# Splitting the first bf16 part of the gate tiles between ScalarE and VectorE

A Trainium2 kernel in raw Bass, reviewed for correctness before it was run.

## The reference

~~~python
import numpy as np
import jax
import jax.numpy as jnp
def _softmax(x, axis=-1):
    return jax.nn.softmax(x, axis=axis)
def _gelu(x):
    return jax.nn.gelu(x, approximate=True)
def _silu(x):
    return jax.nn.silu(x)
def _sigmoid(x):
    return jax.nn.sigmoid(x)
def _layernorm(x, axis=-1, eps=1e-05):
    m = jnp.mean(x, axis=axis, keepdims=True)
    v = jnp.var(x, axis=axis, keepdims=True)
    return (x - m) / jnp.sqrt(v + eps)
def _scatter_add(tgt, idx, src, axis=0):
    return tgt.at[idx].add(src)
def _segment_sum(src, seg, n):
    return jax.ops.segment_sum(src, seg, n)
kernel_name = 'mk_seq_postln_d1_jaxref_r8_77414c'
def setup_inputs(seed: int=0):
    np.random.seed(seed)
    _w = jnp.asarray
    def _L0_attn_setup():
        import math
        import jax, jax.numpy as jnp
        import numpy as np
        EMBED_DIM = 128
        NUM_HEADS = 16
        HEAD_DIM = EMBED_DIM // NUM_HEADS
        def _xavier(key, fan_in, fan_out):
            lim = math.sqrt(6.0 / (fan_in + fan_out))
            return jax.random.uniform(key, (fan_out, fan_in), jnp.float32, -lim, lim)
        key = jax.random.key(seed)
        kx, kq, kk, kv, ko = jax.random.split(key, 5)
        B, L = (4, 256)
        x = jax.random.normal(kx, (B, L, EMBED_DIM), jnp.float32)
        return {'x': x, 'wq': _xavier(kq, EMBED_DIM, EMBED_DIM), 'bq': jnp.zeros((EMBED_DIM,), jnp.float32), 'wk': _xavier(kk, EMBED_DIM, EMBED_DIM), 'bk': jnp.zeros((EMBED_DIM,), jnp.float32), 'wv': _xavier(kv, EMBED_DIM, EMBED_DIM), 'bv': jnp.zeros((EMBED_DIM,), jnp.float32), 'wo': _xavier(ko, EMBED_DIM, EMBED_DIM), 'bo': jnp.zeros((EMBED_DIM,), jnp.float32)}
    _L0_attn_in = _L0_attn_setup()
    def _L0_ffn_setup():
        import jax, jax.numpy as jnp
        import numpy as np
        D_IN, D_HID = (128, 512)
        def _ternary(key, shape):
            return jax.random.randint(key, shape, -1, 2).astype(jnp.float32)
        def _tlin(x, w, s):
            return jnp.einsum('bsi,oi->bso', x, w) * s
        key = jax.random.key(seed)
        ks = jax.random.split(key, 12)
        inv = lambda fan: 1.0 / np.sqrt(fan).astype(np.float32)
        return {'x': jax.random.normal(ks[0], (4, 256, D_IN), dtype=jnp.float32), 'w1_w': _ternary(ks[1], (D_HID, D_IN)), 'w1_s': jax.random.uniform(ks[2], (D_HID,), dtype=jnp.float32) * inv(D_IN), 'w2_w': _ternary(ks[3], (D_HID, D_IN)), 'w2_s': jax.random.uniform(ks[4], (D_HID,), dtype=jnp.float32) * inv(D_IN), 'h1_w': _ternary(ks[5], (D_HID, D_HID)), 'h1_s': jax.random.uniform(ks[6], (D_HID,), dtype=jnp.float32) * inv(D_HID), 'h2_w': _ternary(ks[7], (D_HID, D_HID)), 'h2_s': jax.random.uniform(ks[8], (D_HID,), dtype=jnp.float32) * inv(D_HID), 'w3_w': _ternary(ks[9], (D_IN, D_HID)), 'w3_s': jax.random.uniform(ks[10], (D_IN,), dtype=jnp.float32) * inv(D_HID)}
    _L0_ffn_in = _L0_ffn_setup()
    _d = {'L0_attn_x': _L0_attn_in['x'], 'L0_attn_wq': _L0_attn_in['wq'], 'L0_attn_bq': _L0_attn_in['bq'], 'L0_attn_wk': _L0_attn_in['wk'], 'L0_attn_bk': _L0_attn_in['bk'], 'L0_attn_wv': _L0_attn_in['wv'], 'L0_attn_bv': _L0_attn_in['bv'], 'L0_attn_wo': _L0_attn_in['wo'], 'L0_attn_bo': _L0_attn_in['bo'], 'L0_ffn_w1_w': _L0_ffn_in['w1_w'], 'L0_ffn_w1_s': _L0_ffn_in['w1_s'], 'L0_ffn_w2_w': _L0_ffn_in['w2_w'], 'L0_ffn_w2_s': _L0_ffn_in['w2_s'], 'L0_ffn_h1_w': _L0_ffn_in['h1_w'], 'L0_ffn_h1_s': _L0_ffn_in['h1_s'], 'L0_ffn_h2_w': _L0_ffn_in['h2_w'], 'L0_ffn_h2_s': _L0_ffn_in['h2_s'], 'L0_ffn_w3_w': _L0_ffn_in['w3_w'], 'L0_ffn_w3_s': _L0_ffn_in['w3_s']}
    _x0 = _d['L0_attn_x']
    _d['L0_attn_x'] = jax.random.normal(jax.random.fold_in(jax.random.key(seed), 1), (2, 1024, 128), dtype=_x0.dtype)
    del _x0
    return _d
def reference(L0_attn_x, L0_attn_wq, L0_attn_bq, L0_attn_wk, L0_attn_bk, L0_attn_wv, L0_attn_bv, L0_attn_wo, L0_attn_bo, L0_ffn_w1_w, L0_ffn_w1_s, L0_ffn_w2_w, L0_ffn_w2_s, L0_ffn_h1_w, L0_ffn_h1_s, L0_ffn_h2_w, L0_ffn_h2_s, L0_ffn_w3_w, L0_ffn_w3_s):
    def _L0_attn_ref(x, wq, bq, wk, bk, wv, bv, wo, bo):
        import math
        import jax, jax.numpy as jnp
        import numpy as np
        EMBED_DIM = 128
        NUM_HEADS = 16
        HEAD_DIM = EMBED_DIM // NUM_HEADS
        def _xavier(key, fan_in, fan_out):
            lim = math.sqrt(6.0 / (fan_in + fan_out))
            return jax.random.uniform(key, (fan_out, fan_in), jnp.float32, -lim, lim)
        B, L, D = x.shape
        H, Dh = (NUM_HEADS, HEAD_DIM)
        def proj(w, b):
            return (jnp.einsum('bld,ed->ble', x, w) + b).reshape(B, L, H, Dh).transpose(0, 2, 1, 3)
        q, k, v = (proj(wq, bq), proj(wk, bk), proj(wv, bv))
        scale = 1.0 / math.sqrt(H)
        scores = jnp.einsum('bhqd,bhkd->bhqk', q, k) * scale
        attn = jax.nn.softmax(scores, axis=-1)
        out = jnp.einsum('bhqk,bhkd->bhqd', attn, v)
        out = out.transpose(0, 2, 1, 3).reshape(B, L, D)
        return jnp.einsum('bld,ed->ble', out, wo) + bo
    def _L0_ffn_ref(x, w1_w, w1_s, w2_w, w2_s, h1_w, h1_s, h2_w, h2_s, w3_w, w3_s):
        import jax, jax.numpy as jnp
        import numpy as np
        D_IN, D_HID = (128, 512)
        def _ternary(key, shape):
            return jax.random.randint(key, shape, -1, 2).astype(jnp.float32)
        def _tlin(x, w, s):
            return jnp.einsum('bsi,oi->bso', x, w) * s
        h = jax.nn.silu(_tlin(x, w1_w, w1_s)) * _tlin(x, w2_w, w2_s)
        h = jax.nn.gelu(_tlin(h, h1_w, h1_s), approximate=False)
        h = jax.nn.gelu(_tlin(h, h2_w, h2_s), approximate=False)
        return _tlin(h, w3_w, w3_s)
    x = L0_attn_x
    x = _layernorm(x + _L0_attn_ref(x, L0_attn_wq, L0_attn_bq, L0_attn_wk, L0_attn_bk, L0_attn_wv, L0_attn_bv, L0_attn_wo, L0_attn_bo), axis=-1)
    x = _layernorm(x + _L0_ffn_ref(x, L0_ffn_w1_w, L0_ffn_w1_s, L0_ffn_w2_w, L0_ffn_w2_s, L0_ffn_h1_w, L0_ffn_h1_s, L0_ffn_h2_w, L0_ffn_h2_s, L0_ffn_w3_w, L0_ffn_w3_s), axis=-1)
    return x
_drawn_inputs = setup_inputs
def setup_inputs(seed=0):
    import zlib
    import numpy as np
    out = dict(_drawn_inputs(seed))
    spreads = {'L0_attn_bq': (0.0, 0.8),
     'L0_attn_bk': (0.0, 0.8),
     'L0_attn_bv': (0.0, 0.1),
     'L0_attn_bo': (0.0, 0.1)}
    factors = {'L0_ffn_w1_w': 8.0,
     'L0_ffn_w1_s': 8.0,
     'L0_ffn_w2_w': 8.0,
     'L0_ffn_w2_s': 8.0,
     'L0_ffn_h1_w': 8.0,
     'L0_ffn_h1_s': 8.0,
     'L0_ffn_h2_w': 8.0,
     'L0_ffn_h2_s': 8.0,
     'L0_ffn_w3_w': 8.0,
     'L0_ffn_w3_s': 8.0}
    for name, (base, spread) in spreads.items():
        noise = np.random.default_rng([zlib.crc32(name.encode()), seed]).standard_normal(out[name].shape)
        drawn = base * np.exp(spread * noise) if base else spread * noise
        out[name] = jnp.asarray(drawn.astype(out[name].dtype))
    for name, factor in factors.items():
        out[name] = (out[name] * factor).astype(out[name].dtype)
    return out
~~~

## The kernel before

This version passed the check below.

Parts that the change does not touch are left out, as marked.

~~~python
from contextlib import ExitStack
import concourse.bass as bass
from concourse import mybir
ALU = mybir.AluOpType
ACT = mybir.ActivationFunctionType
AX = mybir.AxisListType
F32 = mybir.dt.float32
BF16 = mybir.dt.bfloat16
P = 128
B, L, D = 2, 1024, 128
H, DH = 16, 8
HID = 512
TOK = B * L
SCALE = 1.0 / H ** 0.5
EPS = 1e-5
C = 512
NC_ = TOK // C
HG = 4
NG = H // HG
G_ALL = B * NG
QC = L // C
U_ALL = G_ALL * QC
KT = L // P
PARTS = 3
ROWS = DH * PARTS * PARTS
MROWS = ROWS + PARTS
QT = C // P
TURNS = HG * QT
LEAD = 7
TSTEP = 5
PER = 4
STEPS = PER * KT
ITERS = U_ALL // PER
LOAD_INC = [16 * (PARTS + 1), 16 * PARTS]
STORE_INC = 16 * PARTS
MROW_INC = 16
MT = HID // P
TILES = C // P
ST_BANK = [0, 1, 7, 1]
MAX_BANK, PV_BANK, T_BANK = 2, 6, 7
JOB_BANKS = [0, 1, 6, 7]
WO_BANK, X1T_BANK, INEXACT_BANK = [2, 3, 6, 7], [5, 4, 6, 7], 4
GATE_BANK, GELU_BANK, W3_BANK = 0, 4, 0
SLICE = {"w1": 0, "w2": 1, "h1": 2, "h2": 2 + MT, "w3": 2 + 2 * MT}
SLICES = 3 + 2 * MT
WINDOWS = (2, 3, 4, 2)
FLAGGED = 8
ORDER = [("gate", 0), ("gate", 1), ("h1", 0), ("h1", 1), ("gate", 2), ("gate", 3)]
ORDER += [("h1", c) for c in (2, 3)] + [("h2", c) for c in range(NC_)]
RING = 4
MOVES = [(0, 0, 8), (1, 0, 6), (1, 6, 7), (1, 7, 8)]
MOVED = [16 * HG * NG, 16 * HG * (NG - 1), 16 * HG, 16 * HG]
PIECES = [(3, 0, 2), (3, 2, 4)]
DVE_JOBS = [0, 1, 2]
JOBS = [("k", 0), ("k", 1), ("q", 0), ("q", 1), ("k", 2), ("k", 3), ("q", 2), ("q", 3)]
def build(nc, xT, x, wqT, wkT, wvT, woT, bq, bk, bv, bo, w1T, w2T, h1T, h2T, w3T,
          w1s, w2s, h1s, h2s, w3s, k_dram, q_dram, den_dram, out):
    with ExitStack() as ctx:
        def sb(name, shape, dt=F32):
            return ctx.enter_context(nc.sbuf_tensor(name, shape, dt))
        def sem(name):
            return ctx.enter_context(nc.semaphore(name))
        xT_sb = sb("xT_sb", [P, TOK])
        xres = sb("xres", [P, TOK // P, D])
        wq_sb, wk_sb, wv_sb = (sb(f"w{n}_sb", [P, D]) for n in "qkv")
        wo_sb = wq_sb
        w_sb = sb("w_sb", [P, SLICES, HID])
        w_first = sb("w_first", [P, SLICES, HID], BF16)
        w_more = w_sb[:, :, :].rearrange("p n c -> p (n c)").bitcast(BF16)\
            .rearrange("p (n a c) -> p n a c", a=2, c=HID)
        w_left = sb("w_left", [P, HID])
        bq_sb, bk_sb = sb("bq_sb", [P, 1]), sb("bk_sb", [P, 1])
        bv_bc, bo_bc, s3_bc = (sb(n, [P, D]) for n in ("bv_bc", "bo_bc", "s3_bc"))
        s_sb = {n: sb(f"{n}_sb", [P, MT]) for n in ("w1s", "w2s", "h1s", "h2s")}
        ident, ident_bf = sb("ident", [P, P]), sb("ident_bf", [P, P], BF16)
        arena = [sb(f"arena{n}", [P, PARTS * MT * TOK], BF16) for n in range(2)]
        hid = [a[:, :].rearrange("p (i m t) -> p i m t", i=PARTS, m=MT) for a in arena]
        qk = arena[0][:, 0:4 * HG * L]
        qx = qk[:, 0:2 * HG * L].rearrange("p (s c h t) -> p s c h t", s=2, c=QC, h=HG)
        kx = qk[:, 2 * HG * L:4 * HG * L].rearrange("p (s h t) -> p s h t", s=2, h=HG)
        proj = arena[0][:, 4 * HG * L:].bitcast(F32).rearrange("p (n c) -> p n c", c=C)
        attn = arena[1][:, 0:2 * U_ALL * C].bitcast(F32).rearrange("p (u c) -> p u c", c=C)
        probs = arena[1][:, 2 * U_ALL * C:].bitcast(F32).rearrange("p (s h c) -> p s h c", s=2, h=HG)
        prt = sb("prt", [P, 2 * PARTS * TOK], BF16)
        part = {n: prt[:, a * PARTS * TOK:(a + 1) * PARTS * TOK].rearrange("p (i t) -> p i t", i=PARTS)
                for a, n in enumerate("qk")}
        den = prt[:, 0:2 * TOK].bitcast(F32)
        x1T = prt[:, 2 * TOK:5 * TOK].rearrange("p (i t) -> p i t", i=PARTS)
        gate = prt[:, 5 * TOK:6 * TOK].bitcast(F32).rearrange("p (s c) -> p s c", s=2)
        attn_c = xT_sb
        den_c = [sb(f"den_c{n}", [P, 16 * k]) for n, k in enumerate((8, 6, 1, 1))]
# ... lines 92 to 98 left out
        x1 = v_sb[:, :, :, :].rearrange("p g k e -> p (g k e)").rearrange("p (t d) -> p t d", d=D)
        hf = sb("hf", [P, RING, C])
        nonzero = hf[:, :, :].rearrange("p n c -> p (n c)").bitcast(BF16)\
            .rearrange("p (n c) -> p n c", c=HID)
        ones = sb("ones", [P, 1], BF16)
# ... lines 104 to 110 left out
        ps = ctx.enter_context(nc.psum_tensor("ps", [P, 8, C], F32))
        ps_t = ps[:, T_BANK, :].bitcast(BF16)[:, 0:P]
        in_x = [sem(f"in_x{c}") for c in range(NC_)]
        in_k, in_q, in_v = sem("in_k"), sem("in_q"), sem("in_v")
        in_bk, in_bq = sem("in_bk"), sem("in_bq")
# ... lines 116 to 129 left out
        k_out = [sem(f"k_out{b}") for b in range(B)]
        q_out = [sem(f"q_out{c}") for c in range(NC_)]
        rows_in = [[sem(f"rows_in{s}{c}") for c in range(QC)] for s in range(2)]
        v_staged = sem("v_staged")
        max_scores = sem("max_scores")
        max_taken = sem("max_taken")
        msplit_step = sem("msplit_step")
        max_split = sem("max_split")
        max_turned = sem("max_turned")
        max_copied = sem("max_copied")
        mrow_in = [sem(f"mrow_in{s}") for s in range(2)]
        scores = sem("scores")
        exp_done = sem("exp_done")
        pv_done = sem("pv_done")
        unit_out = sem("unit_out")
        moved = [sem(f"moved{n}") for n in range(len(MOVES))]
        den_in = [sem(f"den_in{n}") for n in range(len(MOVES))]
        den_ready = sem("den_ready")
        den_out = sem("den_out")
        den_back = [sem(f"den_back{n}") for n in range(len(MOVES))]
        xres_ready = sem("xres_ready")
        in_w = sem("in_w")
        w_step = sem("w_step")
        flagged = sem("flagged")
        counted = sem("counted")
        inexact_set = sem("inexact_set")
        chunk_normed = sem("chunk_normed")
        wo_done = sem("wo_done")
        z_step = sem("z_step")
        z_ready = sem("z_ready")
        stats_ready = sem("stats_ready")
        var_ready = sem("var_ready")
        pow_step = sem("pow_step")
        rstd_ready = sem("rstd_ready")
        x1_ready = sem("x1_ready")
        x1_turned = sem("x1_turned")
        x1_split = sem("x1_split")
        x1T_ready = sem("x1T_ready")
        tile_mm = sem("tile_mm")
        tile_act = sem("tile_act")
        gated = sem("gated")
        part1 = sem("part1")
        left1 = sem("left1")
        part2 = sem("part2")
        hid_ready = sem("hid_ready")
        last_step = sem("last_step")
        last_ready = sem("last_ready")
        w3_done = sem("w3_done")
        out_ready = sem("out_ready")
        out_in = sem("out_in")
        block = ctx.enter_context(nc.Block())
        @block.sync
        def _(sp):
            xT_c = xT.rearrange("p (c t) -> c p t", c=NC_)
            sp.dma_start(xT_sb[:, 0:C], xT_c[0]).then_inc(in_x[0], 16)
            sp.dma_start(bk_sb[:], bk).then_inc(in_bk, 16)
            sp.dma_start(xT_sb[:, C:2 * C], xT_c[1]).then_inc(in_x[1], 16)
            sp.dma_start(bq_sb[:], bq).then_inc(in_bq, 16)
            sp.dma_start(wv_sb[:], wvT).then_inc(in_v, 16)
            for c in range(2, NC_):
                sp.dma_start(xT_sb[:, c * C:(c + 1) * C], xT_c[c]).then_inc(in_x[c], 16)
            sp.dma_start(bv_bc[:], bv.partition_broadcast(P)).then_inc(in_v, 16)
            def store_k(b, i):
                sp.dma_start(k_dram[i, :, b * NG:(b + 1) * NG].rearrange("d g h t -> (g h) d t"),
                             part["k"][:, i, b * L:(b + 1) * L]).then_inc(k_out[b], 16)
            def store_q(c, i):
                b, qc = c // QC, c % QC
                sp.dma_start(q_dram[i, :, qc, b * NG:(b + 1) * NG].rearrange("d g h t -> (g h) d t"),
                             part["q"][:, i, c * C:(c + 1) * C]).then_inc(q_out[c], 16)
            def load_k(g, slot):
                src = k_dram[:, :, bass.ds(g, 1)].rearrange("j d o h t -> o (j d) (h t)")
                sp.dma_start(kx[0:ROWS, slot].rearrange("r h t -> r (h t)"),
                             src.broadcast_to([PARTS, PARTS * DH, HG * L])).then_inc(rows_in[slot][0], 16)
            def load_q(g, slot, qc):
                for i in range(PARTS):
                    r = slice(DH * PARTS * i, DH * PARTS * (i + 1))
                    src = q_dram[i, :, qc, bass.ds(g, 1)].rearrange("d o h t -> o d (h t)")
                    sp.dma_start(qx[r, slot, qc].rearrange("r h t -> r (h t)"),
                                 src.broadcast_to([PARTS, DH, HG * C])).then_inc(rows_in[slot][qc], 16)
            def load_rows(g, slot):
                load_k(g, slot)
                load_q(g, slot, 0)
# ... lines 212 to 218 left out
            for i in range(PARTS):
                if i == 0:
                    sp.wait_ge(split_act, 2)
                else:
                    sp.wait_ge(split_dve, 4 + i)
                store_k(0, i)
            for i in range(PARTS):
                if i == 0:
                    sp.wait_ge(split_act, 3)
                else:
                    sp.wait_ge(split_dve, 7 + i)
                store_q(0, i)
# ... lines 231 to 282 left out
            def spread(n):
                b, u0, u1 = MOVES[n]
                sp.wait_ge(den_ready, n + 1)
                g0, g1 = u0 // QC, (u1 + QC - 1) // QC
                t0, t1 = (0, L) if u1 - u0 >= QC else (u0 % QC * C, u0 % QC * C + C)
                dram = den_dram[b, :, g0:g1, t0:t1]
                sp.dma_start(dram, den_c[n][:, :]).then_inc(den_out, 16)
# ... lines 290 to 320 left out
            def store(n, c, t0, t1):
                sp.wait_ge(out_ready, n + 1)
                at = bass.ds(c * TILES + t0, t1 - t0)
                sp.dma_start(out_t[:, at, :], xres[:, at, :]).then_inc(out_in, 16)
            with sp.Fori(0, NC_ - 1) as c:
                store(c, c, 0, TILES)
            for n, (c, t0, t1) in enumerate(PIECES):
                store(n + NC_ - 1, c, t0, t1)
            sp.wait_ge(out_in, 16 * (NC_ - 1 + len(PIECES)))
        @block.scalar
        def _(act):
# ... lines 332 to 338 left out
            for n, (name, c) in enumerate(JOBS):
# ... lines 340 to 342 left out
                nc.scalar.activation(proj[:, n, :], ps[:, JOB_BANKS[n % 4], :], ACT.Identity,
                                     bias=(bq_sb if name == "q" else bk_sb)[:, 0:1]).then_inc(proj_ready, 1)
                act.wait_ge(proj_ready, n + 1)
                nc.scalar.activation(part[name][:, 0, c * C:(c + 1) * C], proj[:, n, :],
# ... lines 347 to 356 left out
            def units(i, last):
                for k in range(STEPS):
                    if not (last and k == STEPS - 1):
                        exps(i, k + 1, (0, 1, 2))
                    if k % KT == KT - 1:
                        act.wait_ge(pv_done, i * STEPS + k + 1)
                        nc.scalar.activation(attn_flat[:, bass.ds(i * (PER * C) + k // KT * C, C)],
                                             ps[:, PV_BANK, :], ACT.Copy).then_inc(unit_out, 1)
                    if not (last and k == STEPS - 1):
                        exps(i, k + 1, (3,))
                    if k % KT == TSTEP and not (last and k // KT == PER - 1):
                        copy_max(i, k // KT + 1)
            copy_max(0, 0)
            exps(0, 0)
            with act.Fori(0, ITERS - 1) as i:
                units(i, False)
            units(ITERS - 1, True)
            def first(order, name, c, m):
                at = order * MT + m
                act.wait_ge(tile_mm, at + 1)
                if name == "gate":
                    if c > 0 or m >= 2:
                        act.wait_ge(gated, c * MT + m - 1)
                    nc.scalar.activation(gate[:, m % 2, :], ps[:, GATE_BANK + 2 * (m % 2), :], ACT.Silu,
                                         scale=s_sb["w1s"][:, m:m + 1]).then_inc(tile_act, 1)
                else:
                    act.wait_ge(hid_ready, at - RING + 1)
                    nc.scalar.activation(hf[:, m % RING, :], ps[:, GELU_BANK + m % 2, :], ACT.Gelu,
                                         scale=s_sb[name + "s"][:, m:m + 1]).then_inc(tile_act, 1)
            def second(order, name, c, m):
                if name == "gate":
                    act.wait_ge(gated, c * MT + m + 1)
                else:
                    act.wait_ge(tile_act, order * MT + m + 1)
                nc.scalar.activation(hid[name == "h1"][:, 0, m, bass.ds(c * C, C)], hf[:, m % RING, :],
                                     ACT.Copy).then_inc(part1, 1)
            def third(order, name, c, m):
                act.wait_ge(left1, order * MT + m + 1)
                nc.scalar.activation(hid[name == "h1"][:, 1, m, bass.ds(c * C, C)], hf[:, m % RING, :],
                                     ACT.Copy).then_inc(part2, 1)
            def steps(tiles, arena_from=None):
                for n in range(len(tiles) + 2):
                    if n < len(tiles):
                        if n == arena_from:
                            for k in range(len(MOVES)):
                                act.wait_ge(moved[k], MOVED[k])
                                act.wait_ge(den_in[k], 64)
                        first(*tiles[n])
                    if 0 <= n - 1 < len(tiles):
                        second(*tiles[n - 1])
                    if n >= 2:
                        third(*tiles[n - 2])
                    if n + 1 < len(tiles) and tiles[n + 1][1] != tiles[n][1]:
                        warm(ACT.Silu if tiles[n + 1][1] == "gate" else ACT.Gelu)
            warm(ACT.Silu)
            act.wait_ge(in_ffn, 80)
            steps([(order, name, c, m) for order, (name, c) in enumerate(ORDER[0:6]) for m in range(MT)],
                  ORDER.index(("h1", 0)) * MT)
            warm(ACT.Gelu)
            with act.Fori(2, NC_) as c:
                steps([(c + 4, "h1", c, m) for m in range(MT)])
            with act.Fori(0, NC_ - 1) as c:
                steps([(c + 8, "h2", c, m) for m in range(MT)])
            last = (len(ORDER) - 1, "h2", NC_ - 1)
            for m in range(MT):
                first(*last, m)
                second(*last, m)
                if m > 0:
                    third(*last, m - 1)
        @block.gpsimd
        def _(pool):
            nc.gpsimd.memset(zeros[:], 0.0).then_inc(zeros_set, 1)
            nc.gpsimd.memset(ones[:], 1.0).then_inc(ones_set, 1)
            none = zeros[:, 0:1].broadcast_to([P, C])
            def split(n, steps, done):
                name, c = JOBS[n]
                at = slice(c * C, (c + 1) * C)
                pool.wait_ge(split_act, n + 1)
                nc.gpsimd.tensor_tensor(proj[:, n, :], proj[:, n, :], part[name][:, 0, at],
                                        ALU.subtract).then_inc(steps, 1)
                pool.wait_ge(steps, done + 1)
                nc.gpsimd.tensor_tensor(part[name][:, 1, at], proj[:, n, :], none, ALU.add).then_inc(steps, 1)
                pool.wait_ge(steps, done + 2)
                nc.gpsimd.tensor_tensor(part[name][:, 2, at], proj[:, n, :], part[name][:, 1, at],
                                        ALU.subtract).then_inc(steps, 1)
            nc.gpsimd.memset(ident[:], 1.0).then_inc(ident_ready, 1)
            pool.wait_ge(ident_ready, 1)
            nc.gpsimd.affine_select(out=ident[:], in_=ident[:], compare_op=ALU.is_equal, fill=0.0, base=0,
# ... lines 445 to 480 left out
            split(7, split_pool, 9)
            pool.wait_ge(v_ready, NC_)
            def split_w(n):
                w, first, second, third = w_sb[:, n, :], w_first[:, n, :], w_more[:, n, 0, :], w_more[:, n, 1, :]
# ... lines 485 to 508 left out
            def third_x1(c):
                pool.wait_ge(x1_split, 3 * c + 3)
                nc.gpsimd.tensor_tensor(x1T[:, 2, c * C:(c + 1) * C], xr[:, c % 2, :],
                                        x1T[:, 1, c * C:(c + 1) * C], ALU.subtract).then_inc(x1T_ready, 1)
            def thirds(order, name, c, tiles=MT):
                dst = hid[name == "h1"]
                for m in range(tiles):
                    pool.wait_ge(part2, order * MT + m + 1)
                    nc.gpsimd.tensor_tensor(dst[:, 2, m, bass.ds(c * C, C)], hf[:, m % RING, :],
                                            dst[:, 1, m, bass.ds(c * C, C)], ALU.subtract)\
                      .then_inc(hid_ready, 1)
# ... lines 520 to 532 left out
            for c in (0, 1):
                third_x1(c)
            thirds(0, "gate", 0)
            thirds(1, "gate", 1)
            for c in (2, 3):
                rstds(c, c % 2, TILES)
# ... lines 539 to 541 left out
            thirds(3, "h1", 1)
            thirds(4, "gate", 2)
            thirds(5, "gate", 3)
            with pool.Fori(2, NC_) as c:
                thirds(c + 4, "h1", c)
            thirds(8, "h2", 0)
            for c in range(1, NC_):
                thirds(c + 8, "h2", c, MT if c < NC_ - 1 else MT - 1)
                rstds(c + (NC_ - 1), (c - 1) % 2, TILES)
            for n, (c, t0, t1) in enumerate(PIECES):
                rstds(n + 2 * NC_ - 1, 1 - n, t1 - t0)
        @block.vector
        def _(dve):
            nc.vector.memset(kx[64:MROWS, 0, :, :], 1.0).then_inc(rows_set[0], 1)
            def split(n):
                name, c = JOBS[n]
                at = slice(c * C, (c + 1) * C)
                done = 3 * DVE_JOBS.index(n)
                dve.wait_ge(split_act, n + 1)
                nc.vector.tensor_tensor(proj[:, n, :], proj[:, n, :], part[name][:, 0, at],
                                        ALU.subtract).then_inc(split_dve, 1)
                dve.wait_ge(split_dve, done + 1)
                nc.vector.tensor_copy(part[name][:, 1, at], proj[:, n, :]).then_inc(split_dve, 1)
                dve.wait_ge(split_dve, done + 2)
                nc.vector.tensor_tensor(part[name][:, 2, at], proj[:, n, :], part[name][:, 1, at],
                                        ALU.subtract).then_inc(split_dve, 1)
            for n in DVE_JOBS:
                split(n)
            dve.wait_ge(in_v, 32)
            for c in range(NC_):
                dve.wait_ge(v_proj, c + 1)
                b, k0 = c // (NC_ // B), (c % (NC_ // B)) * TILES
                nc.vector.tensor_tensor(
                    v_sb[:, b * NG:(b + 1) * NG, k0:k0 + TILES, :],
                    ps[:, MAX_BANK + c, :].rearrange("p (t g e) -> p g t e", t=TILES, g=NG),
# ... lines 577 to 579 left out
            def turn(i, t):
                dve.wait_ge(max_scores, i * (PER * TURNS) + t + 1)
                if t % TURNS == 0 and t >= 2 * TURNS:
                    dve.wait_ge(max_split, i * PER + t // TURNS - 1)
                bank = MAX_BANK + 2 * (t % 2)
                nc.vector.tensor_reduce(negmax[:, t // TURNS % 2, t % TURNS:t % TURNS + 1],
                                        ps[:, bank:bank + 2, :], AX.XY, ALU.max, negate=True)\
                  .then_inc(max_taken, 1)
# ... lines 588 to 593 left out
            def invert(n):
                dve.wait_ge(den_in[n], 64)
                nc.vector.reciprocal(den_c[n][:], den_c[n][:]).then_inc(den_ready, 1)
            def norm(c):
                if c == 0:
# ... lines 599 to 606 left out
                at = slice(c * C, (c + 1) * C)
                nc.vector.tensor_tensor(attn_c[:, at], attn_c[:, at], den[:, at], ALU.mult)\
                  .then_inc(chunk_normed, 1)
            def flag(n0, n1):
                dve.wait_ge(w_step, 4 * n1)
                nc.vector.tensor_scalar(nonzero[:, 0:n1 - n0, :], w_more[:, n0:n1, 0, :], 0.0, None,
                                        ALU.not_equal).then_inc(flagged, 1)
            def statistics(n, slot, psum, add, scaled=False):
                tiles = add.shape[1]
                zc = z[:, slot, 0:tiles]
                psum = psum.rearrange("p (t d) -> p t d", t=tiles)
                if scaled:
                    nc.vector.tensor_tensor(zc, psum, s3_bc[:, :].unsqueeze(1).broadcast_to([P, tiles, D]),
                                            ALU.mult).then_inc(z_step, 1)
                    dve.wait_ge(z_step, n - (NC_ - 1))
                nc.vector.tensor_tensor(zc, zc if scaled else psum, add, ALU.add).then_inc(z_ready, 1)
                dve.wait_ge(z_ready, n + 1)
                for t in range(tiles):
                    ins = nc.vector.bn_stats(stats[:, t, :], zc[:, t, :])
                ins.then_inc(stats_ready, 1)
                dve.wait_ge(stats_ready, n + 1)
                for t in range(tiles):
                    ins = nc.vector.bn_aggr(mv[:, slot, t, :], stats[:, t, :])
                ins.then_inc(var_ready, 1)
            def normalize(n, slot, dst):
                dve.wait_ge(rstd_ready, n + 1)
                for t in range(dst.shape[1]):
                    ins = nc.vector.tensor_scalar(dst[:, t, :], z[:, slot, t, :], mv[:, slot, t, 0:1],
                                                  rstd[:, slot, t:t + 1], ALU.subtract, ALU.mult)
                return ins
            def first_stats(c):
                dve.wait_ge(wo_done, c + 1)
                if c == 0:
                    dve.wait_ge(xres_ready, 1)
                if c >= 2:
                    dve.wait_ge(x1T_ready, c - 1)
                statistics(c, c % 2, ps[:, WO_BANK[c], :], xres[:, c * TILES:(c + 1) * TILES, :])
            def first_apply(c):
                if c == 0:
                    dve.wait_ge(v_staged, G_ALL)
                normalize(c, c % 2, x1[:, c * TILES:(c + 1) * TILES, :]).then_inc(x1_ready, 1)
            def split_x1(c):
                at = slice(c * C, (c + 1) * C)
                bank = ps[:, X1T_BANK[c], :]
                dve.wait_ge(x1_turned, c + 1)
                nc.vector.tensor_copy(x1T[:, 0, at], bank).then_inc(x1_split, 1)
                dve.wait_ge(x1_split, 3 * c + 1)
                nc.vector.tensor_tensor(xr[:, c % 2, :], bank, x1T[:, 0, at], ALU.subtract)\
                  .then_inc(x1_split, 1)
                dve.wait_ge(x1_split, 3 * c + 2)
                nc.vector.tensor_copy(x1T[:, 1, at], xr[:, c % 2, :]).then_inc(x1_split, 1)
            def gate_tile(order, c, m):
                at = order * MT + m
                dve.wait_ge(tile_act, at + 1)
                if order > 0:
                    dve.wait_ge(hid_ready, at - RING + 1)
                nc.vector.scalar_tensor_tensor(
                    out=hf[:, m % RING, :], in0=ps[:, GATE_BANK + 2 * (m % 2) + 1, :],
                    scalar=s_sb["w2s"][:, m:m + 1], in1=gate[:, m % 2, :],
                    op0=ALU.mult, op1=ALU.mult).then_inc(gated, 1)
            def leave(order, name, c, m):
                dve.wait_ge(part1, order * MT + m + 1)
                nc.vector.tensor_tensor(hf[:, m % RING, :], hf[:, m % RING, :],
                                        hid[name == "h1"][:, 0, m, bass.ds(c * C, C)], ALU.subtract)\
                  .then_inc(left1, 1)
            def steps(chunks, between={}):
                tiles = [(order, name, c, m) for order, name, c in chunks for m in range(MT)]
                for n in range(len(tiles) + 1):
                    if n < len(tiles):
                        order, name, c, m = tiles[n]
                        if name == "gate":
                            gate_tile(order, c, m)
                    if n > 0:
                        leave(*tiles[n - 1])
                    if n in between:
                        between[n]()
            for k in range(STEPS):
                for t in (TURNS + LEAD + 2 * k, TURNS + LEAD + 2 * k + 1):
                    if t < PER * TURNS:
                        turn(ITERS - 1, t)
                if k == KT:
                    invert(0)
            norm(0)
            norm(1)
            flag(0, FLAGGED)
            first_stats(0)
            invert(1)
            first_apply(0)
            dve.wait_ge(counted, 1)
            flag(FLAGGED, SLICES)
            first_stats(1)
            dve.wait_ge(counted, 2)
            nc.vector.tensor_reduce(any_more[:], ps[0:1, INEXACT_BANK, :], AX.X, ALU.max)\
              .then_inc(flagged, 1)
            dve.wait_ge(flagged, 3)
            nc.vector.tensor_scalar(inexact[:], any_more[:], 0.0, None, ALU.is_gt).then_inc(inexact_set, 1)
            first_apply(1)
            split_x1(0)
            invert(2)
            split_x1(1)
            dve.wait_ge(in_ffn, 80)
            steps([(0, "gate", 0), (1, "gate", 1)], {MT: lambda: invert(3), MT + 2: lambda: norm(2)})
            norm(3)
            first_stats(2)
# ... lines 711 to 715 left out
            split_x1(3)
            steps([(3, "h1", 1), (4, "gate", 2), (5, "gate", 3)])
            with dve.Fori(2, NC_) as c:
                steps([(c + 4, "h1", c)])
            pieces = [(c, 0, TILES, W3_BANK + (c + 1) % 2, c % 2) for c in range(NC_ - 1)]
            pieces += [(c, t0, t1, W3_BANK + 2 + n, 1 - n) for n, (c, t0, t1) in enumerate(PIECES)]
            def last_stats(n):
                c, t0, t1, bank, slot = pieces[n]
                dve.wait_ge(w3_done, n + 1)
                statistics(n + NC_, slot, ps[:, bank, 0:(t1 - t0) * P],
                           x1[:, c * TILES + t0:c * TILES + t1, :], True)
            def last_apply(n):
                c, t0, t1, bank, slot = pieces[n]
                normalize(n + NC_, slot, xres[:, c * TILES + t0:c * TILES + t1, :]).then_inc(out_ready, 1)
            steps([(8, "h2", 0)])
            for c in (1, 2):
# ... lines 732 to 734 left out
            steps([(11, "h2", 3)])
            at = slice((NC_ - 1) * C, NC_ * C)
            dve.wait_ge(left1, len(ORDER) * MT)
            nc.vector.tensor_copy(hid[0][:, 1, MT - 1, at], hf[:, (MT - 1) % RING, :]).then_inc(last_step, 1)
            dve.wait_ge(last_step, 1)
            nc.vector.tensor_tensor(hid[0][:, 2, MT - 1, at], hf[:, (MT - 1) % RING, :],
                                    hid[0][:, 1, MT - 1, at], ALU.subtract).then_inc(last_ready, 1)
            last_stats(2)
            last_stats(3)
# ... lines 744 to 749 left out
        def _(pe):
            for n, (name, c) in enumerate(JOBS):
# ... lines 752 to 756 left out
                if n >= 4:
                    pe.wait_ge(proj_ready, n - 3)
                nc.tensor.matmul(ps[:, JOB_BANKS[n % 4], :], (wq_sb if name == "q" else wk_sb)[:],
                                 xT_sb[:, c * C:(c + 1) * C], start=True, stop=True).then_inc(job_done, 1)
                if n == 3:
                    pe.wait_ge(in_v, 32)
                    for c in range(NC_):
                        pe.wait_ge(in_x[c], 16)
                        for t in range(TILES):
# ... lines 766 to 788 left out
            def score(i, k, h, last=False):
                w, kt = k // KT, k % KT
                slot, qc = w // QC % 2, w % QC
                if k > 0 or h == 3:
                    pe.wait_ge(exp_done, i * (STEPS * HG) + k * HG + (1 - HG, 0, 3 - HG, 2)[h])
                if h == 2 and kt == TSTEP + 2 and not (last and w == PER - 1):
                    pe.wait_ge(max_copied, i * PER + w + 2)
                if kt == 0 and h == 0:
                    pe.wait_ge(mrow_in[w % 2], i * (PER // 2 * MROW_INC) + (w // 2 + 1) * MROW_INC)
                nc.tensor.matmul(ps[:, ST_BANK[h], :], kx[0:MROWS, slot, h, kt * P:(kt + 1) * P],
                                 qx[0:MROWS, slot, qc, h, :], start=True, stop=True)\
                  .then_inc(scores, 1)
            def product(i, k):
                w, kt = k // KT, k % KT
                if kt == 0 and w % QC == 0:
                    pe.wait_ge(v_staged, i * (PER // QC) + w // QC + 1)
                pe.wait_ge(exp_done, i * (STEPS * HG) + k * HG + HG)
# ... lines 806 to 809 left out
                ins.then_inc(pv_done, 1)
            pe.wait_ge(v_ready, NC_)
            def busy(n):
                for _ in range(n):
                    nc.tensor.matmul(ps[:, PV_BANK, :], part["k"][:, 0, 0:P], part["k"][:, 0, 0:C],
                                     start=True, stop=True)
            for t in range(TURNS + LEAD):
# ... lines 817 to 820 left out
                if t == TURNS + 2:
                    pe.wait_ge(proj_ready, len(JOBS))
                    pe.wait_ge(ident_ready, 3)
                    turn_max(0, 0)
# ... lines 825 to 852 left out
            def count(n0, n1):
                pe.wait_ge(flagged, 1 if n0 == 0 else 2)
                for n in range(n0, n1):
                    ins = nc.tensor.matmul(ps[0:1, INEXACT_BANK, :], ones[:], nonzero[:, n - n0, :],
                                           start=(n == 0), stop=(n == SLICES - 1))
                ins.then_inc(counted, 1)
            BEHIND = {STEPS - 9: (out_proj, 0), STEPS - 8: (out_proj, 1),
                      STEPS - 7: (count, 0, FLAGGED), STEPS - 5: (count, FLAGGED, SLICES),
                      STEPS - 4: (turn_x1, 0), STEPS - 2: (turn_x1, 1)}
            def units(i, last):
                for k in range(STEPS):
                    more = not (last and k == STEPS - 1)
                    t = TURNS + LEAD + 2 * k
                    end = PER * TURNS if last else 2 * PER * TURNS
                    for h in (0, 1, 2):
                        if more:
# ... lines 869 to 876 left out
                    if t + 1 < end:
                        turn(i, t + 1, 0)
                        turn(i, t + 1, 1)
                    if k % KT == TSTEP and not (last and k // KT == PER - 1):
                        turn_max(i, k // KT + 1)
                    if last and k in BEHIND:
                        stage, *of = BEHIND[k]
                        stage(*of)
# ... lines 885 to 889 left out
            def product_sum(dst, ks, operands):
                def product(a, j, k, start, stop):
                    stationary, moving = operands(a, j, k)
                    return nc.tensor.matmul(dst, stationary, moving, start=start, stop=stop)
                for k in range(ks):
                    for j in range(PARTS):
                        if (k, j) != (ks - 1, PARTS - 1):
                            product(0, j, k, k + j == 0, False)
                with pe.If(more_parts > 0):
                    for a in range(1, PARTS):
                        for k in range(ks):
                            for j in range(PARTS):
                                product(a, j, k, False, False)
                return product(0, PARTS - 1, ks - 1, False, True)
            def weight(a, n, cols):
                return w_first[:, n, cols] if a == 0 else w_more[:, n, a - 1, cols]
            def gate_tile(c, m):
                if c > 0 or m >= 2:
                    pe.wait_ge(gated, c * MT + m - 1)
                cols, at = slice(m * P, (m + 1) * P), slice(c * C, (c + 1) * C)
                for n, name in enumerate(("w1", "w2")):
                    ins = product_sum(ps[:, GATE_BANK + 2 * (m % 2) + n, :], 1,
                                      lambda a, j, k: (weight(a, SLICE[name], cols), x1T[:, j, at]))
                ins.then_inc(tile_mm, 1)
            def gelu_tile(order, name, c, m):
                cols, src = slice(m * P, (m + 1) * P), hid[name == "h2"]
                pe.wait_ge(tile_act, order * MT + m - 1)
                product_sum(ps[:, GELU_BANK + m % 2, :], MT,
                            lambda a, j, k: (weight(a, SLICE[name] + k, cols), src[:, j, k, bass.ds(c * C, C)]))\
# ... lines 919 to 942 left out
            def w3_products(c, bank, t0, t1):
                pe.wait_ge(hid_ready, min((c + 9) * MT, len(ORDER) * MT - 1))
                for t in range(t0, t1):
                    at = slice(c * C + t * P, c * C + (t + 1) * P)
# ... lines 947 to 959 left out
def kernel(L0_attn_x, L0_attn_wq, L0_attn_bq, L0_attn_wk, L0_attn_bk, L0_attn_wv, L0_attn_bv,
# ... lines 961 to 983 left out
    args = {n: nc.dram_tensor(f"in_{n}", a.shape, F32, kind="ExternalInput").ap() for n, a in arrays.items()}
    k_dram = nc.dram_tensor("parts_k", (PARTS, DH, G_ALL, HG, L), BF16, kind="Internal").ap()
    q_dram = nc.dram_tensor("parts_q", (PARTS, DH, QC, G_ALL, HG, C), BF16, kind="Internal").ap()
    den_dram = nc.dram_tensor("den", (B, HG, NG, L), F32, kind="Internal").ap()
    out = nc.dram_tensor("out", (TOK, D), F32, kind="ExternalOutput").ap()
# ... lines 989 to 992 left out
~~~

## The change

In the feed-forward stage each hidden tile is split into three bf16 parts, and ScalarE makes the first part of every tile. The change gives VectorE the first part of the odd gate tiles, since VectorE has just produced `hf` for them, and so takes eight copies off ScalarE's queue. A new semaphore, `part1_dve`, orders VectorE's copy before its own subtraction. A helper, `act_parts`, recomputes how many `part1` increments ScalarE has made by any later tile.

~~~diff
--- before.py
+++ after.py
@@ -47,8 +47,14 @@
 FLAGGED = 8
 ORDER = [("gate", 0), ("gate", 1), ("h1", 0), ("h1", 1), ("gate", 2), ("gate", 3)]
 ORDER += [("h1", c) for c in (2, 3)] + [("h2", c) for c in range(NC_)]
 RING = 4
+def act_parts(order, name, m):
+    if name == "gate":
+        before = sum(n == "gate" for n, _ in ORDER[0:order])
+        return order * MT + m + 1 - before * (MT // 2) - (m + 1) // 2
+    before = NC_ if not isinstance(order, int) else sum(n == "gate" for n, _ in ORDER[0:order])
+    return order * MT + (m + 1 - before * (MT // 2))
 MOVES = [(0, 0, 8), (1, 0, 6), (1, 6, 7), (1, 7, 8)]
 MOVED = [16 * HG * NG, 16 * HG * (NG - 1), 16 * HG, 16 * HG]
 PIECES = [(3, 0, 2), (3, 2, 4)]
 DVE_JOBS = [0, 1, 2]
@@ -168,8 +174,9 @@
         tile_mm = sem("tile_mm")
         tile_act = sem("tile_act")
         gated = sem("gated")
         part1 = sem("part1")
+        part1_dve = sem("part1_dve")
         left1 = sem("left1")
         part2 = sem("part2")
         hid_ready = sem("hid_ready")
         last_step = sem("last_step")
@@ -401,9 +408,9 @@
                             for k in range(len(MOVES)):
                                 act.wait_ge(moved[k], MOVED[k])
                                 act.wait_ge(den_in[k], 64)
                         first(*tiles[n])
-                    if 0 <= n - 1 < len(tiles):
+                    if 0 <= n - 1 < len(tiles) and not (tiles[n - 1][1] == "gate" and tiles[n - 1][3] % 2):
                         second(*tiles[n - 1])
                     if n >= 2:
                         third(*tiles[n - 2])
                     if n + 1 < len(tiles) and tiles[n + 1][1] != tiles[n][1]:
@@ -664,9 +671,16 @@
                     out=hf[:, m % RING, :], in0=ps[:, GATE_BANK + 2 * (m % 2) + 1, :],
                     scalar=s_sb["w2s"][:, m:m + 1], in1=gate[:, m % 2, :],
                     op0=ALU.mult, op1=ALU.mult).then_inc(gated, 1)
             def leave(order, name, c, m):
-                dve.wait_ge(part1, order * MT + m + 1)
+                if name == "gate" and m % 2:
+                    made = sum(n == "gate" for n, _ in ORDER[0:order]) * (MT // 2) + m // 2 + 1
+                    dve.wait_ge(gated, c * MT + m + 1)
+                    nc.vector.tensor_copy(hid[0][:, 0, m, c * C:(c + 1) * C], hf[:, m % RING, :])\
+                      .then_inc(part1_dve, 1)
+                    dve.wait_ge(part1_dve, made)
+                else:
+                    dve.wait_ge(part1, act_parts(order, name, m))
                 nc.vector.tensor_tensor(hf[:, m % RING, :], hf[:, m % RING, :],
                                         hid[name == "h1"][:, 0, m, bass.ds(c * C, C)], ALU.subtract)\
                   .then_inc(left1, 1)
             def steps(chunks, between={}):
~~~

## The check

The check is the build for the chip, then a run in the instruction-level simulator with its race detector on. The run must end, and the outputs must be finite and agree with the reference within bounds. The ways it can end:

A. it passes
B. a data race: two accesses to the same memory (SBUF, PSUM or DRAM) that nothing orders, a PSUM bank conflict among them
C. a semaphore race: a wait that different increments can meet, or an increment or clear that is not ordered with a wait and can change what the wait sees
D. deadlock or hang: instructions wait on each other for ever, whether the build finds the cycle, the simulator stops, or the run times out
E. NaN or inf turns up in an output or on the way
F. wrong values: finite, but they differ from the reference by more than the check allows
G. a read of memory that was never written or still holds another tile's data, or an access out of bounds
H. the build refuses the kernel: no space, an operand or instruction that the hardware rules do not allow, or a check of the builder such as low-precision accumulation
I. the chip stops the program with an error

## The review, before the run

**Counts on `part1`.** This is the riskiest place, because every later `leave` depends on it. ScalarE skips `second` when `tiles[n - 1][1] == "gate" and tiles[n - 1][3] % 2`. Index 3 is `m`, so four gate chunks drop 8 of 48 increments and leave 40.

`act_parts` against the running count:
- Order 0: m=0 gives 1, m=2 gives 0+3-0-1 = 2.
- Order 1: m=0 gives 4+1-2 = 3, m=2 gives 4.
- Order 2 (h1): 8+(m+1-4) = 5..8. Order 3: 9..12.
- Order 4 (gate): m=0 gives 16+1-4 = 13, m=2 gives 14. Order 5: 15, 16.
- Loop, order = c+4, c=2: 24+(m+1-8) = 17..20. c=3: 21..24.
- Order 8 to 11 (h2): 25 up to 44+4-8 = 40.

All are exact. `not isinstance(order, int)` selects `before = NC_`, and the only loop over `leave` shown runs after all four gate chunks. The wait value there is an expression plus a small negative constant. ScalarE's loop already uses `at - RING + 1`, so such arithmetic is in use.

**Counts on `part1_dve`.** `made` is 1,2 / 3,4 / 5,6 / 7,8 for orders 0, 1, 4, 5. VectorE is the only incrementer and the only waiter, in order.

**Order inside the new branch.** `dve.wait_ge(gated, c * MT + m + 1)` orders the copy after the `scalar_tensor_tensor` that wrote `hf`. That instruction is issued one step earlier, so the wait cannot block for ever. `dve.wait_ge(part1_dve, made)` then covers both the read of `hid[0]` part 0 and the in-place overwrite of `hf`. VectorE's pipeline needs such waits even on the same engine, and both are present.

**Readers of the new part 0.** The chain is copy, `part1_dve`, subtraction, `left1`, ScalarE `third`, `part2`, Pool `thirds`, `hid_ready`. The shown w3 reader waits on `hid_ready`. The h1 caller's wait is in left-out lines. No shown PE wait uses `part1`. A PE wait on 48 in the left-out lines would hang, but the tail already has `last_ready`, which follows `left1` 48.

**Arena reuse.** Part 0 of `hid[0]` is elements 0 to 8191 of arena 0, exactly the `qx` region. PE consumed those rows after `rows_in` and `mrow_in`. VectorE's first write there comes after `tile_act`, which follows `tile_mm` and therefore PE's last score matmul. Later h2 writes by ScalarE follow `tile_mm` of h2, which depends on PE having consumed h1. The gate chunks occupy disjoint columns.

**`hf` ring.** A slot is rewritten only after `hid_ready` reaches `at - RING + 1`. That is after Pool's last read, which is after the new copy. In VectorE's `steps`, `gate_tile(n)` precedes `leave(n-1)`, but the two use different slots.

**ScalarE's lost wait on `gated`.** Reuse of `gate[:, m % 2, :]` has its own wait, `c * MT + m - 1`, in `first`. `third` waits on `left1`. Nothing shown relied on the dropped wait.

**PSUM.** The copy goes SBUF to SBUF. Banks 0 to 3 keep their waits on `gated`, and banks 4 and 5 keep theirs on `tile_act`.

**Deadlock.** For tile n, `gate_tile` needs tile n-4 finished by Pool. That needs ScalarE's `third(n-4)`, issued two steps earlier. An even `leave` needs `second` on ScalarE, whose own wait is only for `gated` of that tile. There is no cycle, and there is one ScalarE-to-VectorE hop fewer for odd tiles.

**Operands and numerics.** The shapes are `[P, C]` on both sides, fp32 to bf16, the same kind of `tensor_copy` already used in `split_x1`. The residual is taken from whatever the first part rounded to, so the three-part sum is preserved. No SBUF is added, only one semaphore.

The place that deserves the least trust is the `part1` bookkeeping: the loop form of `act_parts`, and any left-out user of the old count.

Chances: A 91%, B 2%, C 1%, D 3%, E 0.5%, F 1%, G 0.5%, H 1%, I 0%.

Forecast: A.

## The result

The version passed the check.

## An earlier try

An earlier version of this change failed with a data race:

~~~text
RaceCondition: Single-core race (core 0)
READ(hf) without proper synchronization with prior op WRITE(hf) which is DVE instruction #313, but this READ is only synchronized with DVE instructions through #312.
Prior Instruction I-2622 : DVE TensorScalarPtr wait:S[tile_act]>=2 out=[dt.float32@hf_set+512:[[2048, 128], [1, 512]]] in=[dt.float32@ps_set+1536:[[4096, 128], [1, 512]], dt.float32@w2s_sb_set+1:[[4, 128], [1, 1]], dt.float32@prt_set+5632:[[6144, 128], [1, 512]]] op0=AluOpType.mult reverse0=False op1=AluOpType.mult reverse1=False apply_transpose=False is_tensor_scalar_addr=False is_scalar_tensor_tensor=True is_tensor_tensor_scan=False negate_second_output=False  update:S[gated]++1
Current Instruction I-2627 : DVE TensorCopy out=[dt.bfloat16@arena0_set+2048:[[24576, 128], [1, 512]]] in=[dt.float32@hf_set+512:[[2048, 128], [1, 512]]]  update:S[part1_dve]++1
~~~

From that version to this one:

~~~diff
--- before.py
+++ after.py
@@ -668,18 +668,19 @@
                 if order > 0:
                     dve.wait_ge(hid_ready, at - RING + 1)
                 nc.vector.scalar_tensor_tensor(
                     out=hf[:, m % RING, :], in0=ps[:, GATE_BANK + 2 * (m % 2) + 1, :],
                     scalar=s_sb["w2s"][:, m:m + 1], in1=gate[:, m % 2, :],
                     op0=ALU.mult, op1=ALU.mult).then_inc(gated, 1)
             def leave(order, name, c, m):
                 if name == "gate" and m % 2:
                     made = sum(n == "gate" for n, _ in ORDER[0:order]) * (MT // 2) + m // 2 + 1
+                    dve.wait_ge(gated, c * MT + m + 1)
                     nc.vector.tensor_copy(hid[0][:, 0, m, c * C:(c + 1) * C], hf[:, m % RING, :])\
                       .then_inc(part1_dve, 1)
                     dve.wait_ge(part1_dve, made)
                 else:
                     dve.wait_ge(part1, act_parts(order, name, m))
                 nc.vector.tensor_tensor(hf[:, m % RING, :], hf[:, m % RING, :],
                                         hid[name == "h1"][:, 0, m, bass.ds(c * C, C)], ALU.subtract)\
                   .then_inc(left1, 1)
             def steps(chunks, between={}):
~~~

## Which parts matter

Each of these was run through the same check:

- the change without its part at lines 668 to 668 (from `dve.wait_ge(part1, order * MT + m + 1)`) of the kernel before: read memory that it had not written, or went out of bounds ("RuntimeError: Attempt to read data for sbuf tensor arena0 (id: 25) accessed memory that's partially uninitialized")

## Why

**VectorE's copy after its own product.** `gate_tile` writes `hf[:, m % RING, :]` with `scalar_tensor_tensor` and increments `gated`. For odd tiles the new branch of `leave` reads that slot again on the same engine. The line that orders the two is `dve.wait_ge(gated, c * MT + m + 1)`.

The earlier try decides this place, because it differs only by that line and failed with a data race. Its TensorCopy reads `hf_set+512`, which is slot 1, and writes `arena0_set+2048`, which is part 0 of m=1 in chunk 0. The prior write waits for `S[tile_act]>=2`, so at=1, and both belong to tile m=1 of order 0.

Before the change, VectorE's order with its own write ran through ScalarE. `second` waited for `gated`, `part1` followed, and `leave` waited for `part1`. Moving the copy removed that detour, and without the direct wait the waits VectorE had passed reached no later product than tile 0's. That agrees with "only synchronized with DVE instructions through #312" against writer #313. The pass with the line back closes the race.

The index has to use `c`, not `order`. `gated` reaches 16 in all, while order 4 with m=1 would ask for 18. That slip was not run; by the counts it would wait for ever.

**The two halves of the handover.** ScalarE skips `second` for odd gate tiles, so VectorE must write that part. The run that kept the skip but took out the `leave` part read partially uninitialised memory in `arena0`.

The code explains why it did not hang first. The old wait of `leave(1)` was `part1` of 2. On ScalarE, `second(2)` comes before `third(1)` in step n=3, and on VectorE `gate_tile(2)` comes before `leave(1)`. So tile 2's increment could meet a wait meant for tile 1. Part 0 of `hid[0]` lies over `qx`, whose row loads cover 72 of 128 partitions, which fits "partially uninitialized". The message names no instruction, so this path is read from the code.

**The copy before the subtraction.** `leave` then overwrites `hf` in place and reads the new part 0. `dve.wait_ge(part1_dve, made)` orders both, with `made` running 1 to 8 and VectorE the only incrementer. A run without this wait is not shown. By the pattern of the earlier try it would be another race on VectorE.

**The count on `part1`.** ScalarE makes 40 increments in place of 48. `act_parts` gives 1 and 2 for order 0, 5 to 8 for order 2, 17 to 24 over the loop, and 40 at the last tile, each equal to ScalarE's own running count. In the loop `order` is not an `int`, so `before` is `NC_`, which is right because all four gate chunks come earlier.

With the old count left in the even branch, `leave(2)` would wait for 3. The third increment is `second(4)`, which stands behind `third(2)` in ScalarE's order. `third(2)` waits for `left1` of 3, which `leave(2)` makes. That deadlock was not run.

**Later readers.** The subtraction, `left1`, `third`, `part2` and Pool's `thirds` still follow in a chain to `hid_ready`, so readers that wait for `hid_ready` also follow the new copy.

The evidence does not settle whether each constant is the only one that passes, nor whether the change saves time.

## On a chip

The pass says nothing of speed: the Trainium skill's page "SBUF — State Buffer" says a VectorE copy or cast between SBUF tensors can take the port pair shared with GpSimd for the whole instruction. The eight moved copies may therefore hold up Pool's `thirds`, and no timing is shown.

## The review in hindsight

The forecast was right. The step that decided it was "Order inside the new branch". It matched the wait on `gated` to the write of `hf`, the wait on `part1_dve` to the in-place overwrite, and stated that VectorE needs both on its own queue. The earlier try confirms the first of these. The table of `part1` counts closed the other main risk with numbers.

One sentence holds for the new code but is too broad for the kernel before: "Nothing shown relied on the dropped wait." The old `leave` did rely on it, since ScalarE's wait on `gated` inside `second` was what carried VectorE's own write of `hf` back to VectorE through `part1`. The new direct wait replaces it. The review named the replacement but not the dependence, which is where the earlier version failed.

The place named as least trusted was the `part1` bookkeeping. The run with the `leave` part removed takes out the copy and the new count together, so it does not test the bookkeeping alone; the one failure known from a real try was the same-engine order.

## What to carry to other kernels

When work moves from one engine to the engine that produced its input, look for an order that used to come back through the other engine's wait. The producer needs a wait that reaches its own write, or an explicit drain, before it reads the result; the earlier try raced for lack of one, and the Trainium skill's page "VectorE: DVE Perf Modes" says the pipeline drain does not make a same-engine read-after-write safe (measured there on consecutive instructions). Where one side skips a write and its increment, change the other side with it: with the skip kept and the `leave` part taken out, the run read bytes that had not been written.
